# A change to a kernel

A Trainium2 kernel in raw Bass. Each change is traced through the code before it is run; then its result is given, and at the end why.

## The kernel

This version passes the check below. Parts that the changes do not touch are left out, as marked.

~~~python
import concourse.bass as bass
from concourse import mybir
from contextlib import ExitStack
F32 = mybir.dt.float32
F32R = mybir.dt.float32r
ACT = mybir.ActivationFunctionType
ALU = mybir.AluOpType
AX = mybir.AxisListType.X
P = 128
BATCH, LATENTS, DIM = 32, 64, 256
KEYS = 1601
TOK = BATCH * LATENTS
TT = TOK // P
# ... lines 14 to 23 left out
BANK = 512
# ... lines 25 to 40 left out
LN_GROUPS = TOK // BANK
GT = TT // LN_GROUPS
def nothing(engine, g):
    pass
def normalize_and_transpose(nc, tag, x_tok, xn, xn_T, ident, sp_start=None, pool_start=None,
                            pe_before=nothing, act_before=nothing, dve_before=nothing, pe_after=nothing):
# ... lines 47 to 59 left out
        block = ctx.enter_context(nc.Block())
        if sp_start is not None:
            @block.sync
            def _(sp):
                sp_start(sp)
        if pool_start is not None:
            @block.gpsimd
            def _(pool):
                pool_start(pool)
# ... lines 69 to 135 left out
        block = ctx.enter_context(nc.Block())
        @block.sync
        def _(sp):
            sp.dma_start(s.x_tok[:, :, :], d.x.rearrange("(t p) d -> p t d", p=P)).then_inc(loaded, 16)
            sp.wait_ge(loaded, 16)
        @block.gpsimd
        def _(pool):
            nc.gpsimd.memset(s.ident[:, :], 0.0).then_inc(filled, 1)
            pool.wait_ge(filled, 1)
            nc.gpsimd.affine_select(out=s.ident[:, :], in_=s.ident[:, :], compare_op=ALU.not_equal, fill=1.0,
                                    base=0, pattern=[[-1, P]], channel_multiplier=1).then_inc(filled, 1)
def project_queries(nc, d, s, xn_T):
    with ExitStack() as ctx:
# ... lines 149 to 153 left out
        banks = [ctx.enter_context(nc.psum_tensor(f"q_bank{i}", [P, BANK], F32)) for i in range(4)]
        loaded = ctx.enter_context(nc.semaphore("q_loaded"))
        mask_made = ctx.enter_context(nc.semaphore("mask_made"))
        hi_made = ctx.enter_context(nc.semaphore("weights_hi_made"))
        projected = ctx.enter_context(nc.semaphore("q_projected"))
        copied = ctx.enter_context(nc.semaphore("q_copied"))
        block = ctx.enter_context(nc.Block())
        @block.sync
        def _(sp):
            for dst, src in ((wq, d.W_Q), (wk, d.W_K), (wv, d.W_V)):
                sp.dma_start(dst[:, :, :], src.rearrange("(k p) n -> p k n", p=P)).then_inc(loaded, 16)
            sp.dma_start(bq[:, :], column_tiles(d.b_Q), allow_slow_non_contiguous=True).then_inc(loaded, 16)
            sp.dma_start(s.bk[:, :], column_tiles(d.b_K), allow_slow_non_contiguous=True).then_inc(loaded, 16)
        @block.gpsimd
        def _(pool):
            nc.gpsimd.memset(s.one[:, :], 1.0)
            nc.gpsimd.memset(tile_mask[:, :], 1.0).then_inc(mask_made, 1)
            pool.wait_ge(mask_made, 1)
            nc.gpsimd.affine_select(out=tile_mask[:, :], in_=tile_mask[:, :], compare_op=ALU.is_ge,
                                    fill=0.0, base=0, pattern=[[-HD, HPM]], channel_multiplier=1) \
                .then_inc(mask_made, 1)
            pool.wait_ge(mask_made, 2)
            nc.gpsimd.affine_select(out=tile_mask[:, :], in_=tile_mask[:, :], compare_op=ALU.is_ge,
                                    fill=0.0, base=HD - 1, pattern=[[HD, HPM]], channel_multiplier=-1) \
                .then_inc(mask_made, 1)
            pool.wait_ge(mask_made, 3)
            nc.gpsimd.tensor_tensor(s.head_mask[:, :], tile_mask[:, 0:HPG], tile_mask[:, HPG:HPM], ALU.add) \
                .then_inc(mask_made, 1)
# ... lines 182 to 202 left out
        def _(pe):
            pe.wait_ge(loaded, 80)
            n = 0
            for m in range(KD):
                for c in range(TOK // BANK):
                    if n >= 4:
                        pe.wait_ge(copied, 2 * (n - 3))
                    for k in range(KD):
                        last = nc.tensor.matmul(banks[n % 4][:, :], wq[:, k, m * P:(m + 1) * P],
                                                xn_T[:, k, c * BANK:(c + 1) * BANK],
                                                start=(k == 0), stop=(k == KD - 1))
                    last.then_inc(projected, 1)
                    n += 1
        @block.scalar
        def _(act):
            n = 0
            for m in range(KD):
                for c in range(TOK // BANK):
                    act.wait_ge(projected, n + 1)
                    for g in (2 * m, 2 * m + 1):
                        natural, other = lo_side(g), hi_side(g)
                        nc.scalar.activation(s.queries[natural, g, c * BANK:(c + 1) * BANK], banks[n % 4][natural, :],
                                             ACT.Identity, bias=bq[natural, m:m + 1]).then_inc(copied, 1)
                    n += 1
# ... lines 227 to 252 left out
        def sb(name, shape, dt=F32):
            return ctx.enter_context(nc.sbuf_tensor(name, shape, dt))
        def sem(name):
            return ctx.enter_context(nc.semaphore(name))
# ... lines 257 to 291 left out
        block = ctx.enter_context(nc.Block())
        NC = len(CHUNKS)
        n_v = sum(u is not None and u[0] == "v" for u in UNITS)
        pairs = (batches - 1) // 2
# ... lines 296 to 303 left out
        def _(sp):
            def load(b):
                for c, (start, size) in enumerate(CHUNKS):
                    g = b * NC + c
                    if not isinstance(b, int) or g >= 2:
                        sp.wait_ge(lo_split, g - 1)
                    sp.dma_start(s.ctx_whole[c % 2][:, :, 0:size],
                                 d.ctx_T[bass.ds(b, 1), :, start:start + size]
                                 .rearrange("a (k p) s -> p (a k) s", p=P)).then_inc(ctx_loaded[c % 2], 16)
            load(0)
            with sp.Fori(1, batches) as b:
                load(b)
# ... lines 316 to 335 left out
            def split(b, c):
                n = even(CHUNKS[c][1])
                pool.wait_ge(hi_split, b * NC + c + 1)
                nc.gpsimd.tensor_tensor(ctx_lo[c % 2][:, :, 0:n], s.ctx_whole[c % 2][:, :, 0:n],
                                        ctx_hi[c % 2][:, :, 0:n].bitcast(F32), ALU.subtract).then_inc(lo_split, 1)
# ... lines 341 to 376 left out
            def split(b, c):
                g = b * NC + c
                n = even(CHUNKS[c][1])
                dve.wait_ge(ctx_loaded[c % 2], (b * (NC // 2) + c // 2 + 1) * 16)
                if not isinstance(b, int) or g >= 2:
                    before = LAST_OF_CHUNK[c - 2] + (NU if c >= 2 else 0)
                    dve.wait_ge(unit_done, (b - 1) * NU + before + 1)
                nc.vector.tensor_copy(ctx_hi[c % 2][:, :, 0:n], s.ctx_whole[c % 2][:, :, 0:n]) \
                    .then_inc(hi_split, 1)
# ... lines 386 to 613 left out
    def sb(name, shape, dt=F32):
        return ctx.enter_context(nc.sbuf_tensor(name, shape, dt))
# ... lines 616 to 623 left out
def attention_output(nc, d, s, xn, xn_T):
    with ExitStack() as ctx:
        def sb(name, shape, dt=F32):
            return ctx.enter_context(nc.sbuf_tensor(name, shape, dt))
        def sem(name):
            return ctx.enter_context(nc.semaphore(name))
        G = HEADS // 4
        SPREAD_RING, OUTS_RING = 2, 3
# ... lines 632 to 641 left out
        spread = [ctx.enter_context(nc.psum_tensor(f"o_spread{i}", [P, PAIR, G * LATENTS], F32)) for i in range(SPREAD_RING)]
        outs = [ctx.enter_context(nc.psum_tensor(f"o_outs{i}", [P, BANK], F32)) for i in range(OUTS_RING)]
        loaded, cleared, sums_loaded = sem("o_loaded"), sem("o_cleared"), sem("o_sums_loaded")
# ... lines 645 to 648 left out
        projected, added, bias_added = sem("o_projected"), sem("o_added"), sem("o_bias_added")
# ... lines 650 to 663 left out
        def act_start(act):
            act.dma_start(bo[:, :], d.b_O.rearrange("(a n) -> a n", a=1).to_broadcast([P, DIM])).then_inc(loaded, 16)
            act.wait_ge(cleared, 2)
            for j in range(4):
                rows = slice(32 * j, 32 * j + HD)
# ... lines 669 to 679 left out
        def pool_start(pool):
# ... lines 681 to 685 left out
            nc.gpsimd.affine_select(out=row_of[:, :, :], in_=row_of[:, :, :], compare_op=ALU.not_equal, fill=1.0,
                                    base=0, pattern=[[-1, P], [0, 32]], channel_multiplier=1) \
# ... lines 688 to 692 left out
        def spread_inverses(pe, c):
            for t in range(CT * c, CT * (c + 1)):
                if t >= SPREAD_RING:
                    pe.wait_ge(divided, t + 1 - SPREAD_RING)
                for i in range(PAIR):
                    b = PAIR * t + i
                    last = nc.tensor.matmul(spread[t % SPREAD_RING][:, i, :],
# ... lines 700 to 702 left out
        def project(pe, c):
            pe.wait_ge(biased, G * (c + 1))
            for t in range(CT * c, CT * (c + 1)):
                if t >= OUTS_RING:
                    pe.wait_ge(added, t + 1 - OUTS_RING)
                for g in range(G):
                    last = nc.tensor.matmul(outs[t % OUTS_RING][:, 0:DIM], mixed_T[:, g, t * P:(t + 1) * P], wo[:, g, :],
# ... lines 710 to 745 left out
BC_COLS = 96
NCH = TOK // BANK
def ssm_weights(nc, ctx, s):
    def sb(name, shape):
        return ctx.enter_context(nc.sbuf_tensor(name, shape, F32))
# ... lines 751 to 773 left out
def ssm_projections(nc, d, s, xn_T):
    with ExitStack() as ctx:
        def sb(name, shape, dt=F32):
            return ctx.enter_context(nc.sbuf_tensor(name, shape, dt))
        def sem(name):
            return ctx.enter_context(nc.semaphore(name))
        BANKS, RING, ZRING = 8, 6, 4
# ... lines 781 to 786 left out
        banks = [ctx.enter_context(nc.psum_tensor(f"s_bank{i}", [P, BANK], F32)) for i in range(BANKS)]
        cleared, filled = sem("s_cleared"), sem("s_filled")
# ... lines 789 to 794 left out
        block = ctx.enter_context(nc.Block())
# ... lines 796 to 799 left out
        def _(sp):
            sp.wait_ge(xp_done, NCH)
            for i in range(2):
                sp.dma_start(d.bc[i, :, :], xp[32 * (i + 1):32 * (i + 1) + STATE, :]).then_inc(bc_stored, 16)
            for n in range(PIECES):
                m, cols = piece(n)
                sp.wait_ge(z_done, n + 1)
                sp.dma_start(d.z[m, :, cols], z[n % ZRING][:, :]).then_inc(z_stored[n % ZRING], 16)
            for i in range(ZRING):
                sp.wait_ge(z_stored[i], 16 * PIECES // ZRING)
            sp.wait_ge(bc_stored, 32)
        @block.gpsimd
        def _(pool):
            def lose(n):
                m, cols = piece(n)
                pool.wait_ge(rounded, n + 1)
                nc.gpsimd.tensor_tensor(lost[n % RING][:, :], s.delta[:, m, cols], lost[n % RING][:, :],
                                        ALU.subtract).then_inc(lost_ready, 1)
            for n in range(RING):
                lose(n)
            for n in range(PIECES):
                m, cols = piece(n)
                pool.wait_ge(dt_done, n + 1)
                nc.gpsimd.tensor_tensor(s.dtx[:, m, cols], s.delta[:, m, cols], s.xs[:, m, cols], ALU.mult)
                if n + RING < PIECES:
                    lose(n + RING)
        @block.tensor
        def _(pe):
# ... lines 828 to 838 left out
            def from_tokens(n, m, cols):
                out = bank(n)
                for k in range(KD):
                    last = nc.tensor.matmul(out[:, :], s.win[:, k, m * P:(m + 1) * P], xn_T[:, k, cols],
# ... lines 843 to 846 left out
            for c in range(NCH):
# ... lines 848 to 850 left out
                for k in range(KI):
                    last = nc.tensor.matmul(out[0:BC_COLS, :], s.wx[:, k, :], s.xs[:, k, cols],
# ... lines 853 to 927 left out
def ssm_scan(nc, d, s):
    with ExitStack() as ctx:
        def sb(name, shape, dt=F32):
            return ctx.enter_context(nc.sbuf_tensor(name, shape, dt))
        def sem(name):
            return ctx.enter_context(nc.semaphore(name))
# ... lines 934 to 945 left out
        y_added, y_done = sem("y_added"), sem("y_done")
        a_signed, wout_loaded = sem("a_signed"), sem("wout_loaded")
        block = ctx.enter_context(nc.Block())
# ... lines 949 to 979 left out
        def _(act):
            act.wait_ge(a_signed, 1)
            act.wait_ge(da_cut, KI)
            for half in range(HALVES):
                def decay(n, par, r):
                    for k in range(KI):
                        at_least(act, h_done, r + k + 1 - KI)
                        nc.scalar.activation(by_batch(da[k])[:, :, 1:],
                                             by_batch(s.delta[:, k, half * HALF:(half + 1) * HALF])[:, :, 1:],
                                             ACT.Exp, scale=s.a[:, k, bass.ds(n, 1)]).then_inc(da_done, 1)
                each_state(act, half, decay)
        @block.gpsimd
        def _(pool):
            for i in range(KI):
                nc.gpsimd.memset(by_batch(da[i])[:, :, 0:1], 0.0).then_inc(da_cut, 1)
            for half in range(HALVES):
                def terms(n, par, r):
                    pool.wait_ge(b_loaded[par], loads(half, n, par))
                    for k in range(KI):
                        at_least(pool, h_done, r + k + 1 - KI)
                        nc.gpsimd.tensor_tensor(dbx[k], s.dtx[:, k, half * HALF:(half + 1) * HALF],
                                                b_all[par][:, :], ALU.mult).then_inc(dbx_done, 1)
                each_state(pool, half, terms)
        @block.vector
        def _(dve):
            def scan(r, k):
# ... lines 1006 to 1008 left out
                nc.vector.tensor_tensor_scan(h[k][:, :], da[k], dbx[k], 0.0,
                                             ALU.mult, ALU.add).then_inc(h_done, 1)
# ... lines 1011 to 1017 left out
            nc.vector.tensor_scalar(s.a[:, :, :], s.a[:, :, :], -1.0, None, ALU.mult).then_inc(a_signed, 1)
            dve.wait_ge(da_cut, KI)
            for half in range(HALVES):
# ... lines 1021 to 1029 left out
                for k in range(KI):
# ... lines 1031 to 1034 left out
                    nc.vector.scalar_tensor_tensor(yk, s.xs[:, k, cols], s.dp[:, k:k + 1], y[k][:, :],
                                                   ALU.mult, ALU.add).then_inc(y_added, 1)
                    dve.wait_ge(y_added, out + 1)
                    dve.wait_ge(z_loaded[out % 2], 16 * (out // 2 + 1))
                    nc.vector.tensor_tensor(yk, yk, z[out % 2][:, :], ALU.mult).then_inc(y_done, 1)
        @block.tensor
        def _(pe):
            for half in range(HALVES):
                def add_up(n, par, r):
                    for k in range(KI):
# ... lines 1045 to 1047 left out
                        for c in range(HALF // BANK):
                            cols = slice(c * BANK, (c + 1) * BANK)
                            last = nc.tensor.matmul(y[k][:, cols], s.ident[:, :], hc[k % 2][:, cols],
                                                    start=(isinstance(n, int) and n == 0),
                                                    stop=(isinstance(n, int) and n == STATE - 1))
                        last.then_inc(summed, 1)
# ... lines 1054 to 1058 left out
def at_least(engine, semaphore, value):
    if not isinstance(value, int) or value > 0:
        engine.wait_ge(semaphore, value)
def ssm_output(nc, d, s, xn, xn_T, logits_bank):
    with ExitStack() as ctx:
        RING = 3
        banks = [ctx.enter_context(nc.psum_tensor(f"out_bank{i}", [P, BANK], F32)) for i in range(RING)]
        rw = ctx.enter_context(nc.sbuf_tensor("rw", [P, KD, EXPERTS], F32))
        rw_loaded = ctx.enter_context(nc.semaphore("rw_loaded"))
        projected = ctx.enter_context(nc.semaphore("out_projected"))
        added = ctx.enter_context(nc.semaphore("out_added"))
        bias_added = ctx.enter_context(nc.semaphore("out_bias_added"))
# ... lines 1071 to 1076 left out
        def pe_before(pe, g):
            for t in range(g * GT, (g + 1) * GT):
                if t >= RING:
                    pe.wait_ge(added, t + 1 - RING)
                for k in range(KI):
                    last = nc.tensor.matmul(banks[t % RING][:, 0:DIM], s.y[:, k, t * P:(t + 1) * P], s.wout[:, k, :],
                                            start=(k == 0), stop=(k == KI - 1))
                last.then_inc(projected, 1)
# ... lines 1085 to 1090 left out
        def dve_before(dve, g):
            for t in range(g * GT, (g + 1) * GT):
                dve.wait_ge(bias_added, t + 1)
                dve.wait_ge(projected, t + 1)
                nc.vector.tensor_tensor(s.x_tok[:, t, :], s.x_tok[:, t, :], banks[t % RING][:, 0:DIM], ALU.add) \
                    .then_inc(added, 1)
            dve.wait_ge(added, (g + 1) * GT)
        normalize_and_transpose(nc, "ln3", s.x_tok, xn, xn_T, s.ident, sp_start=sp_start, pool_start=pool_start,
                                pe_before=pe_before, dve_before=dve_before, pe_after=pe_after)
# ... lines 1100 to 1108 stand in the diff
        def sem(name):
            return ctx.enter_context(nc.semaphore(name))
        E = EXPERTS
        zeros = sb("zeros", [P, DIM])
# ... lines 1113 to 1121 left out
        before = sb("before", [P, TT, E, E])
        same = sb("same", [P, TT, E, E])
# ... lines 1124 to 1131 left out
        passed = sb("passed", [P, BLOCKS, E])
        block_f = sb("block_f", [P, BLOCKS])
# ... lines 1134 to 1146 stand in the diff
        chosen_ready = sem("chosen_ready")
        counted = sem("r_counted")
        block = ctx.enter_context(nc.Block())
# ... lines 1150 to 1159 stand in the diff
            nc.gpsimd.memset(earlier[:, :], 1.0).then_inc(made, 1)
            nc.gpsimd.memset(lower[:, :, :], 1.0).then_inc(made, 1)
            nc.gpsimd.memset(ones[:, :], 1.0).then_inc(made, 1)
            pool.wait_ge(made, 3)
            nc.gpsimd.affine_select(out=earlier[:, :], in_=earlier[:, :], compare_op=ALU.is_gt, fill=0.0,
                                    base=0, pattern=[[1, P]], channel_multiplier=-1).then_inc(made, 1)
            nc.gpsimd.affine_select(out=lower[:, :, :], in_=lower[:, :, :], compare_op=ALU.is_gt, fill=0.0,
                                    base=0, pattern=[[1, E], [-1, E]], channel_multiplier=0).then_inc(made, 1)
            nc.gpsimd.iota(fill_levels[:, :], pattern=[[SLOTS, MAX_NB]], base=0, channel_multiplier=0,
# ... lines 1169 to 1182 stand in the diff
            nc.scalar.activation(coef[:, :, :], coef[:, :, :], ACT.Exp).then_inc(exped, 1)
        @block.vector
        def _(dve):
            done = [0]
            def then(instruction):
                done[0] += 1
                instruction.then_inc(step, 1)
                dve.wait_ge(step, done[0])
            def over(a, shape):
                axes = "p t e" if len(a.shape) == 3 else "p t"
                return a.rearrange(f"{axes[:-1]}({axes[-1]} a) -> {axes} a", a=1).to_broadcast(shape)
            def across(a, shape):
                if len(a.shape) == 3:
                    return a.rearrange("p t (a e) -> p t a e", a=1).to_broadcast(shape)
# ... lines 1197 to 1203 stand in the diff
            nc.vector.tensor_tensor(coef[:, :, :], L, over(top[:, :], te), ALU.subtract).then_inc(shifted, 1)
            nc.vector.tensor_tensor(before[:, :, :, :], across(L, tee), over(L, tee), ALU.is_gt)
            then(nc.vector.tensor_tensor(same[:, :, :, :], across(L, tee), over(L, tee), ALU.is_equal))
            then(nc.vector.tensor_tensor(same[:, :, :, :], same[:, :, :, :],
                                         lower[:, :, :].rearrange("p (a i) j -> p a i j", a=1).to_broadcast(tee), ALU.mult))
# ... lines 1209 to 1233 left out
            then(nc.vector.tensor_scalar(start[:, :], start[:, :], float(SLOTS), None, ALU.mult))
            then(nc.vector.tensor_tensor(place[:, :, :], counts[:, 0:TT, :], across(start[:, :], te), ALU.add))
            then(nc.vector.tensor_tensor(place[:, :, :], place[:, :, :],
                                         prefix_bank[:, :].rearrange("p (t e) -> p t e", e=E), ALU.add))
            FAR = float(BLOCKS * SLOTS)
# ... lines 1239 to 1250 stand in the diff
        def sem(name):
            return ctx.enter_context(nc.semaphore(name))
# ... lines 1253 to 1263 left out
        rows = [sb(f"rows{i}", [P, ST, DIM]) for i in range(2)]
# ... lines 1265 to 1267 left out
        h_hi = sb("h_hi", [P, KF, SLOTS], F32R)
        h_lo = sb("h_lo", [P, KF, SLOTS], F32R)
        y = [sb(f"y_out{i}", [P, ST, DIM]) for i in range(2)]
        up = [ctx.enter_context(nc.psum_tensor(f"up{i}", [P, BANK], F32)) for i in range(QUARTERS)]
# ... lines 1272 to 1278 stand in the diff
        w1_hi_done, w1_split, w2_hi_done, w2_split = (
            sem("w1_hi_done"), sem("w1_split"), sem("w2_hi_done"), sem("w2_split"))
        b1_chosen = sem("b1_chosen")
        rows_turned, x_hi_done, x_split = sem("rows_turned"), sem("x_hi_done"), sem("x_split")
        up_done, gelu_done, h_hi_done, h_split = sem("up_done"), sem("gelu_done"), sem("h_hi_done"), sem("h_split")
# ... lines 1284 to 1290 stand in the diff
                body(i * 2 + 2, 0, True)
                body(i * 2 + 3, 1, True)
            for j in range(2 * pairs + 2, BLOCKS):
                body(j, j % 2, j + 1 < BLOCKS)
        @block.sync
        def _(sp):
            def load(j, par, more):
                e = sp.value_load(s.block_expert[0:1, bass.ds(j, 1)], min_val=0, max_val=EXPERTS - 1)
                at_least(sp, w1_split, j - 1)
                at_least(sp, w2_split, j - 1)
                sp.dma_start(w1[par][:, :, :], d.w1_T[bass.ds(e, 1), :, :].rearrange("a (k p) f -> p (a k) f", p=P)) \
# ... lines 1302 to 1332 stand in the diff
                if part == 0:
                    dve.wait_ge(w_loaded[par], (j - par) * 16 + 32)
                    at_least(dve, down_done, (j - 1) * ST)
# ... lines 1336 to 1341 left out
                elif part == 2:
                    dve.wait_ge(w2_hi_done, j + 1)
                    nc.vector.tensor_tensor(w2_lo[par][:, :, :], w2[par][:, :, :], w2_hi[par][:, :, :].bitcast(F32),
                                            ALU.subtract).then_inc(w2_split, 1)
                else:
# ... lines 1347 to 1353 stand in the diff
                    nc.vector.tensor_copy(h_hi[:, part, :], hidden[:, part, :]).then_inc(h_hi_done, 1)
                    dve.wait_ge(h_hi_done, j * QUARTERS + q + 1)
                    nc.vector.tensor_tensor(h_lo[:, part, :], hidden[:, part, :], h_hi[:, part, :].bitcast(F32),
                                            ALU.subtract).then_inc(h_split, 1)
# ... lines 1358 to 1368 stand in the diff
            each_block(dve, compute)
        @block.scalar
        def _(act):
# ... lines 1372 to 1381 stand in the diff
                    q, i = divmod(f, FQ)
                    if i == 0:
                        act.wait_ge(up_done, j * QUARTERS + q + 1)
                    nc.scalar.activation(hidden[:, f, :], up[q][:, i * SLOTS:(i + 1) * SLOTS], ACT.Gelu,
# ... lines 1386 to 1402 stand in the diff
                        last = nc.tensor.transpose(turned[:, (k * ST + t) * P:(k * ST + t + 1) * P],
                                                   rows[par][:, t, k * P:(k + 1) * P], s.ident[:, :])
                last.then_inc(rows_turned, 1)
            def compute(j, par, more):
                pe.wait_ge(w1_split, j + 1)
                pe.wait_ge(x_split, j + 1)
                for f in range(KF):
# ... lines 1410 to 1415 left out
                    for n, (w, x, k) in enumerate(parts):
                        last = nc.tensor.matmul(up[q][:, i * SLOTS:(i + 1) * SLOTS], w[par][:, k, cols], x[par][:, k, :],
                                                start=(n == 0), stop=(n == len(parts) - 1))
                    if i == FQ - 1:
                        last.then_inc(up_done, 1)
# ... lines 1421 to 1424 left out
                for f in range(KF):
# ... lines 1426 to 1428 left out
                    for t in range(ST):
                        for n, (h, w) in enumerate(((h_hi, w2_hi), (h_hi, w2_lo), (h_lo, w2_hi))):
                            last = nc.tensor.matmul(down[t][:, 0:DIM], h[:, f, t * P:(t + 1) * P], w[par][:, f, :],
                                                    start=(f == 0 and n == 0), stop=(f == KF - 1 and n == 2))
                        if f == KF - 1:
                            last.then_inc(down_done, 1)
            turn(0, 0)
# ... lines 1436 to 1470 stand in the diff
            return ctx.enter_context(nc.sbuf_tensor(name, shape, dt))
        x_tok, ident = sb("x_tok", [P, TT, DIM]), sb("ident", [P, P])
        with ExitStack() as inner:
# ... lines 1474 to 1476 left out
            with ExitStack() as first:
                xn_T = first.enter_context(nc.sbuf_tensor("xn_T1", [P, KD, TOK], F32))
                xn = first.enter_context(nc.sbuf_tensor("xn1", [P, TT, DIM], F32))
                normalize_and_transpose(nc, "ln1", x_tok, xn, xn_T, ident)
                project_queries(nc, d, s, xn_T)
            attention(nc, d, s)
# ... lines 1483 to 1489 stand in the diff
                inner.enter_context(nc.sbuf_tensor("dp", [P, KI], F32))
            ssm_weights(nc, inner, s)
            xn_T = inner.enter_context(nc.sbuf_tensor("xn_T", [P, KD, TOK], F32))
            attention_output(nc, d, s, xn, xn_T)
            s.xs = inner.enter_context(nc.sbuf_tensor("xs", [P, KI, TOK], F32))
            with ExitStack() as scanned:
# ... lines 1496 to 1500 left out
                s.dbx = [xn[:, 4 * k:4 * k + 4, :].rearrange("p t n -> p (t n)") for k in range(KI)]
                s.wout = s.win[:, 0, :].rearrange("p (k n) -> p k n", k=KI)
                s.bout = s.win[:, 1, 0:DIM]
# ... lines 1504 to 1511 stand in the diff
    names = dict(W_Q="xattn_W_Q", b_Q="xattn_b_Q", W_K="xattn_W_K", b_K="xattn_b_K", W_V="xattn_W_V",
# ... lines 1513 to 1523 left out
def build(nc, shapes):
    def array(name):
        return nc.dram_tensor(f"in_{name}", shapes[name], F32, kind="ExternalInput").ap()
# ... lines 1527 to 1534 left out
    d.w1_T, d.b1_T, d.w2_T, d.b2 = array("w1_T"), array("b1_T"), array("w2_T"), array("b2")
# ... lines 1536 to 1543 stand in the diff
    import concourse.bacc as bacc
    from concourse.bass_utils import run_bass_kernel_spmd
# ... lines 1546 to 1550 left out
~~~

## The check

Each version is built for the chip and then run in the instruction-level simulator with its race detector on. The run must end, and the outputs must be finite and agree with the reference within bounds. A version can fail by a data race, a semaphore race, a deadlock, NaN or inf, wrong values, a read of memory that it has not written, or a refusal by the build. The simulator fills memory that was never written with NaN and refuses most reads of bytes that still belong to an earlier tile.

## Change 1, to the kernel above

~~~diff
--- before.py
+++ after.py
@@ -1100,9 +1100,10 @@
 SLOTS = 256
 BLOCKS = (2 * TOK + EXPERTS * (SLOTS - 1)) // SLOTS
 ST = SLOTS // P
+SLOT_TILES = BLOCKS * ST
 MAX_NB = TOK // SLOTS
 U32 = mybir.dt.uint32
-def route(nc, d, s, logits_bank):
+def route(nc, d, s, xn, logits_bank):
     with ExitStack() as ctx:
         def sb(name, shape, dt=F32):
             return ctx.enter_context(nc.sbuf_tensor(name, shape, dt))
@@ -1134,13 +1135,24 @@
         place = sb("place", [P, TT, E])
         masked = sb("masked", [P, TT, E])
         hit = sb("hit", [P, TT, E])
-        row_f = sb("row_f", [P, TT])
+        slot = sb("slot", [P, 2 * TT])
+        tile_starts = sb("tile_starts", [P, SLOT_TILES + 1])
+        reached = sb("reached", [P, 2 * TT, SLOT_TILES + 1])
+        in_tile = sb("in_tile", [P, 2 * TT, SLOT_TILES])
+        tile_count = sb("tile_count", [P, 2 * TT])
+        in_row = sb("in_row", [P, 2 * TT, P])
+        row_index = sb("row_index", [P, P])
+        token_row = sb("token_row", [P, 2 * TT])
+        empty_row = sb("empty_row", [P, 1])
+        empty = sb("empty", [P, SLOT_TILES])
+        slots_bank = ctx.enter_context(nc.psum_tensor("slots_bank", [P, SLOT_TILES], F32))
         prefix_bank = ctx.enter_context(nc.psum_tensor("r_prefix", [P, TT * E], F32))
         total_bank = ctx.enter_context(nc.psum_tensor("r_total", [P, TT * E], F32))
         loaded = sem("r_loaded")
         made = sem("r_made")
         zeros_made = sem("r_zeros_made")
-        cleared = sem("rows_cleared")
+        rows_stored = sem("rows_stored")
+        in_tile_ready, in_row_ready, slots_found = sem("in_tile_ready"), sem("in_row_ready"), sem("slots_found")
         step = sem("r_step")
         shifted = sem("r_shifted")
         exped = sem("r_exp")
@@ -1150,10 +1162,12 @@
         @block.sync
         def _(sp):
             sp.dma_start(rb[:, :], d.router_b.rearrange("(a e) -> a e", a=1).to_broadcast([P, E])).then_inc(loaded, 16)
+            for i in range(2):
+                sp.dma_start(d.rows[0:2 * TOK, :].rearrange("(t p i) n -> p t i n", p=P, i=2)[:, :, i, :], xn[:, :, :]) \
+                    .then_inc(rows_stored, 16)
             sp.wait_ge(zeros_made, 1)
-            sp.dma_start(d.rows.rearrange("(s p) n -> p s n", p=P),
-                         zeros[:, :].rearrange("p (a n) -> p a n", a=1).to_broadcast([P, BLOCKS * ST, DIM])) \
-                .then_inc(cleared, 16)
+            sp.dma_start(d.rows[2 * TOK:2 * TOK + P, :], zeros[:, :]).then_inc(rows_stored, 16)
+            sp.wait_ge(rows_stored, 48)
         @block.gpsimd
         def _(pool):
             nc.gpsimd.memset(zeros[:, :], 0.0).then_inc(zeros_made, 1)
@@ -1169,14 +1183,28 @@
                            allow_small_or_imprecise_dtypes=True).then_inc(made, 1)
             nc.gpsimd.iota(block_index[:, :], pattern=[[1, BLOCKS]], base=0, channel_multiplier=0,
                            allow_small_or_imprecise_dtypes=True).then_inc(made, 1)
-            pool.wait_ge(cleared, 16)
+            nc.gpsimd.iota(tile_starts[:, :], pattern=[[P, SLOT_TILES + 1]], base=0, channel_multiplier=0,
+                           allow_small_or_imprecise_dtypes=True).then_inc(made, 1)
+            nc.gpsimd.iota(row_index[:, :], pattern=[[1, P]], base=0, channel_multiplier=0,
+                           allow_small_or_imprecise_dtypes=True).then_inc(made, 1)
+            nc.gpsimd.iota(token_row[:, :].rearrange("p (i t) -> p i t", i=2), pattern=[[1, 2], [2 * P, TT]], base=1,
+                           channel_multiplier=2, allow_small_or_imprecise_dtypes=True).then_inc(made, 1)
+            nc.gpsimd.iota(empty_row[:, :], pattern=[[0, 1]], base=2 * TOK + 1, channel_multiplier=1,
+                           allow_small_or_imprecise_dtypes=True).then_inc(made, 1)
         @block.tensor
         def _(pe):
-            pe.wait_ge(made, 7)
+            pe.wait_ge(made, 11)
             pe.wait_ge(chosen_ready, 1)
             flat = chosen[:, :, :].rearrange("p t e -> p (t e)")
             nc.tensor.matmul(prefix_bank[:, :], earlier[:, :], flat, start=True, stop=True)
             nc.tensor.matmul(total_bank[:, :], ones[:, :], flat, start=True, stop=True).then_inc(counted, 1)
+            pe.wait_ge(in_tile_ready, 1)
+            for a in range(2 * TT):
+                if a % 8 == 0:
+                    pe.wait_ge(in_row_ready, a // 8 + 1)
+                last = nc.tensor.matmul(slots_bank[:, :], in_row[:, a, :], in_tile[:, a, :],
+                                        start=(a == 0), stop=(a == 2 * TT - 1))
+            last.then_inc(slots_found, 1)
         @block.scalar
         def _(act):
             act.wait_ge(shifted, 1)
@@ -1197,7 +1225,7 @@
                 return a.rearrange("p (a e) -> p a e", a=1).to_broadcast(shape)
             tee, te = [P, TT, E, E], [P, TT, E]
             dve.wait_ge(loaded, 16)
-            dve.wait_ge(made, 7)
+            dve.wait_ge(made, 11)
             L = logits[:, :, :]
             then(nc.vector.tensor_tensor(L, logits_bank[:, :].rearrange("p (t e) -> p t e", e=E), across(rb[:, :], te), ALU.add))
             then(nc.vector.tensor_reduce(top[:, :], L, AX, ALU.max))
@@ -1239,12 +1267,29 @@
             for i, (away, pick) in enumerate(((FAR, ALU.min), (-FAR, ALU.max))):
                 then(nc.vector.tensor_scalar(masked[:, :, :], chosen[:, :, :], -away, away, ALU.mult, ALU.add))
                 then(nc.vector.tensor_tensor(masked[:, :, :], masked[:, :, :], place[:, :, :], ALU.add))
-                then(nc.vector.tensor_reduce(row_f[:, :], masked[:, :, :], AX, pick))
-                nc.vector.tensor_copy(s.row[:, i, :], row_f[:, :])
-                then(nc.vector.tensor_tensor(hit[:, :, :], masked[:, :, :], over(row_f[:, :], te), ALU.is_equal))
+                slot_i = slot[:, i * TT:(i + 1) * TT]
+                then(nc.vector.tensor_reduce(slot_i, masked[:, :, :], AX, pick))
+                then(nc.vector.tensor_tensor(hit[:, :, :], masked[:, :, :], over(slot_i, te), ALU.is_equal))
                 then(nc.vector.tensor_tensor(hit[:, :, :], hit[:, :, :], coef[:, :, :], ALU.mult))
-                then(nc.vector.tensor_reduce(s.weight[:, i, :], hit[:, :, :], AX, ALU.add))
-def experts(nc, d, s, xn):
+                nc.vector.tensor_reduce(s.weight[:, i, :], hit[:, :, :], AX, ALU.add)
+            at = [P, 2 * TT, SLOT_TILES + 1]
+            then(nc.vector.tensor_tensor(reached[:, :, :], over(slot[:, :], at), across(tile_starts[:, :], at), ALU.is_ge))
+            nc.vector.tensor_reduce(tile_count[:, :], reached[:, :, :], AX, ALU.add)
+            then(nc.vector.tensor_tensor(in_tile[:, :, :], reached[:, :, 0:SLOT_TILES], reached[:, :, 1:SLOT_TILES + 1],
+                                         ALU.subtract))
+            then(nc.vector.scalar_tensor_tensor(slot[:, :], tile_count[:, :], -float(P), slot[:, :], ALU.mult, ALU.add))
+            nc.vector.tensor_scalar(slot[:, :], slot[:, :], float(P), None, ALU.add).then_inc(step, 1)
+            done[0] += 1
+            nc.vector.tensor_tensor(in_tile[:, :, :], in_tile[:, :, :],
+                                    over(token_row[:, :], [P, 2 * TT, SLOT_TILES]), ALU.mult).then_inc(in_tile_ready, 1)
+            dve.wait_ge(step, done[0])
+            for a in range(0, 2 * TT, 8):
+                nc.vector.tensor_tensor(in_row[:, a:a + 8, :], over(slot[:, a:a + 8], [P, 8, P]),
+                                        across(row_index[:, :], [P, 8, P]), ALU.is_equal).then_inc(in_row_ready, 1)
+            dve.wait_ge(slots_found, 1)
+            then(nc.vector.tensor_scalar(empty[:, :], slots_bank[:, :], 0.0, empty_row[:, 0:1], ALU.is_equal, ALU.mult))
+            nc.vector.scalar_tensor_tensor(s.slot_row[:, :], slots_bank[:, :], -1.0, empty[:, :], ALU.add, ALU.add)
+def experts(nc, d, s):
     with ExitStack() as ctx:
         def sb(name, shape, dt=F32):
             return ctx.enter_context(nc.sbuf_tensor(name, shape, dt))
@@ -1272,7 +1317,9 @@
         turned = ctx.enter_context(nc.psum_tensor("turned", [P, BANK], F32))
         down = [ctx.enter_context(nc.psum_tensor(f"down{i}", [P, BANK], F32)) for i in range(ST)]
         biases_loaded = sem("biases_loaded")
-        scattered = sem("scattered")
+        rows_in = [sb(f"rows_in{i}", [P, ST], U32) for i in range(2)]
+        rows_out = [sb(f"rows_out{i}", [P, ST], U32) for i in range(2)]
+        rows_in_chosen = sem("rows_in_chosen")
         w_loaded = [sem(f"w_loaded{i}") for i in range(2)]
         rows_loaded = [sem(f"rows_loaded{i}") for i in range(2)]
         y_stored = [sem(f"y_stored{i}") for i in range(2)]
@@ -1284,7 +1331,7 @@
         down_done, y_done = sem("down_done"), sem("y_done2")
         block = ctx.enter_context(nc.Block())
         def each_block(engine, body):
-            pairs = (BLOCKS - 3) // 2
+            pairs = (BLOCKS - 5) // 2
             body(0, 0, True)
             body(1, 1, True)
             with engine.Fori(0, pairs) as i:
@@ -1302,31 +1349,47 @@
                     .then_inc(w_loaded[par], 16)
                 sp.dma_start(w2[par][:, :, :], d.w2_T[bass.ds(e, 1), :, :].rearrange("a (k p) n -> p (a k) n", p=P)) \
                     .then_inc(w_loaded[par], 16)
-                if isinstance(j, int) and j == 0:
-                    sp.wait_ge(scattered, 16 * 2 * TT)
-                at_least(sp, rows_turned, j - 1)
-                sp.dma_start(rows[par][:, :, :], d.rows[bass.ds(j * SLOTS, SLOTS), :]
-                             .rearrange("(t p) n -> p t n", p=P)).then_inc(rows_loaded[par], 16)
             sp.dma_start(b1_all[:, :, :], d.b1_T.rearrange("e p k -> p e k")).then_inc(biases_loaded, 16)
             sp.dma_start(b2_all[:, :, :], d.b2.rearrange("(a e) n -> a e n", a=1).to_broadcast([P, EXPERTS, DIM])) \
                 .then_inc(biases_loaded, 16)
             each_block(sp, load)
+        def is_block(j):
+            return not isinstance(j, int) or j < BLOCKS
         @block.gpsimd
         def _(pool):
-            def split(j, par, more):
+            def gather(j, par):
+                for t in range(ST):
+                    nc.gpsimd.indirect_dma_start(rows[par][:, t, :], None, d.rows,
+                                                 bass.IndirectOffsetOnAxis(rows_in[par][:, t:t + 1], 0)) \
+                        .then_inc(rows_loaded[par], 16)
+            def store(j, par):
+                for t in range(ST):
+                    nc.gpsimd.indirect_dma_start(d.results, bass.IndirectOffsetOnAxis(rows_out[par][:, t:t + 1], 0),
+                                                 y[par][:, t, :], None).then_inc(y_stored[par], 16)
+            def split(j, par):
                 pool.wait_ge(w1_hi_done, j + 1)
                 nc.gpsimd.tensor_tensor(w1_lo[par][:, :, :], w1[par][:, :, :], w1_hi[par][:, :, :].bitcast(F32),
                                         ALU.subtract).then_inc(w1_split, 1)
-            def scatter(t):
-                for i in range(2):
-                    nc.gpsimd.indirect_dma_start(d.rows, bass.IndirectOffsetOnAxis(s.row[:, i, t:t + 1], 0),
-                                                 xn[:, t, :], None).then_inc(scattered, 16)
-            for t in range(TT // 2):
-                scatter(t)
-            split(0, 0, True)
-            for t in range(TT // 2, TT):
-                scatter(t)
-            each_block(pool, lambda j, par, more: None if isinstance(j, int) and j == 0 else split(j, par, more))
+            def beside(j, par, more):
+                if is_block(j + 2):
+                    pool.wait_ge(rows_in_chosen, j + 3)
+                    pool.wait_ge(rows_turned, j + 1)
+                at_least(pool, y_done, j * ST)
+                if more:
+                    split(j + 1, 1 - par)
+                if is_block(j + 2):
+                    gather(j + 2, par)
+                if not isinstance(j, int) or j > 0:
+                    store(j - 1, 1 - par)
+            pool.wait_ge(rows_in_chosen, 2)
+            gather(0, 0)
+            gather(1, 1)
+            split(0, 0)
+            each_block(pool, beside)
+            pool.wait_ge(y_done, BLOCKS * ST)
+            store(BLOCKS - 1, (BLOCKS - 1) % 2)
+            for par in range(2):
+                pool.wait_ge(y_stored[par], 16 * ST * ((BLOCKS + 1 - par) // 2))
         @block.vector
         def _(dve):
             def prepare(j, par, part):
@@ -1347,7 +1410,11 @@
                     dve.wait_ge(x_hi_done, j + 1)
                     nc.vector.tensor_tensor(x_lo[par][:, :, :], turned[:, :].rearrange("p (k n) -> p k n", k=KD),
                                             x_hi[par][:, :, :].bitcast(F32), ALU.subtract).then_inc(x_split, 1)
+            def choose_rows_in(j, par):
+                nc.vector.tensor_copy(rows_in[par][:, :], s.slot_row[:, bass.ds(j * ST, ST)]).then_inc(rows_in_chosen, 1)
             def compute(j, par, more):
+                if is_block(j + 2):
+                    choose_rows_in(j + 2, par)
                 for q in range(QUARTERS):
                     dve.wait_ge(gelu_done, (j * QUARTERS + q + 1) * FQ)
                     part = slice(q * FQ, (q + 1) * FQ)
@@ -1358,11 +1425,14 @@
                     if more:
                         prepare(j + 1, 1 - par, q)
                 e = dve.value_load(s.block_expert[0:1, bass.ds(j, 1)], min_val=0, max_val=EXPERTS - 1)
-                at_least(dve, y_stored[par], (j - par) * 8)
+                at_least(dve, y_stored[par], (j - par) // 2 * 16 * ST if isinstance(j, int) else (j - par) * (8 * ST))
+                nc.vector.tensor_copy(rows_out[par][:, :], s.slot_row[:, bass.ds(j * ST, ST)])
                 for t in range(ST):
                     dve.wait_ge(down_done, j * ST + t + 1)
                     nc.vector.tensor_tensor(y[par][:, t:t + 1, :], down[t][:, 0:DIM].rearrange("p (a n) -> p a n", a=1),
                                             b2_all[:, bass.ds(e, 1), :], ALU.add).then_inc(y_done, 1)
+            choose_rows_in(0, 0)
+            choose_rows_in(1, 1)
             dve.wait_ge(biases_loaded, 32)
             for part in range(4):
                 prepare(0, 0, part)
@@ -1372,10 +1442,6 @@
             def rows_hi(j, par):
                 act.wait_ge(rows_turned, j + 1)
                 nc.scalar.copy(x_hi[par][:, :, :], turned[:, :].rearrange("p (k n) -> p k n", k=KD)).then_inc(x_hi_done, 1)
-            def store(j, par):
-                act.wait_ge(y_done, (j + 1) * ST)
-                act.dma_start(d.results[bass.ds(j * SLOTS, SLOTS), :].rearrange("(t p) n -> p t n", p=P), y[par][:, :, :]) \
-                    .then_inc(y_stored[par], 16)
             def compute(j, par, more):
                 act.wait_ge(b1_chosen, j + 1)
                 for f in range(KF):
@@ -1386,17 +1452,12 @@
                                          bias=b1[par][:, f:f + 1]).then_inc(gelu_done, 1)
                 if more:
                     rows_hi(j + 1, 1 - par)
-                if not isinstance(j, int) or j > 0:
-                    store(j - 1, 1 - par)
             rows_hi(0, 0)
             each_block(act, compute)
-            store(BLOCKS - 1, (BLOCKS - 1) % 2)
-            for par in range(2):
-                act.wait_ge(y_stored[par], 16 * ((BLOCKS + 1 - par) // 2))
         @block.tensor
         def _(pe):
             def turn(j, par):
-                pe.wait_ge(rows_loaded[par], (j - par) * 8 + 16)
+                pe.wait_ge(rows_loaded[par], (j - par) * (8 * ST) + 16 * ST)
                 at_least(pe, x_split, j)
                 for k in range(KD):
                     for t in range(ST):
@@ -1436,35 +1497,34 @@
             each_block(pe, compute)
 def combine(nc, d, s):
     with ExitStack() as ctx:
-        RING = 8
-        fetched = [ctx.enter_context(nc.sbuf_tensor(f"fetched{i}", [P, DIM], F32)) for i in range(RING)]
-        fetched_sem = [ctx.enter_context(nc.semaphore(f"fetched_sem{i}")) for i in range(RING)]
+        fetched = [ctx.enter_context(nc.sbuf_tensor(f"fetched{g}", [P, GT, 2, DIM], F32)) for g in range(LN_GROUPS)]
+        fetched_sem = [ctx.enter_context(nc.semaphore(f"fetched_sem{g}")) for g in range(LN_GROUPS)]
         added = ctx.enter_context(nc.semaphore("c_added"))
         stored = ctx.enter_context(nc.semaphore("stored"))
         block = ctx.enter_context(nc.Block())
-        @block.gpsimd
-        def _(pool):
-            for n in range(2 * TT):
-                t, i = divmod(n, 2)
-                at_least(pool, added, n - RING + 1)
-                nc.gpsimd.indirect_dma_start(fetched[n % RING][:, :], None, d.results,
-                                             bass.IndirectOffsetOnAxis(s.row[:, i, t:t + 1], 0)) \
-                    .then_inc(fetched_sem[n % RING], 16)
+        results = d.results[0:2 * TOK, :].rearrange("(t p i) n -> p t (i n)", p=P, i=2)
+        @block.sync
+        def _(sp):
+            for g in range(LN_GROUPS):
+                sp.dma_start(fetched[g][:, :, :, :].rearrange("p t i n -> p t (i n)"), results[:, g * GT:(g + 1) * GT, :]) \
+                    .then_inc(fetched_sem[g], 16)
+            for g in range(LN_GROUPS):
+                sp.wait_ge(added, 2 * GT * (g + 1))
+                sp.dma_start(d.out[g * BANK:(g + 1) * BANK, :].rearrange("(t p) n -> p t n", p=P),
+                             s.x_tok[:, g * GT:(g + 1) * GT, :]).then_inc(stored, 16)
+            sp.wait_ge(stored, 16 * LN_GROUPS)
         @block.vector
         def _(dve):
-            for n in range(2 * TT):
-                t, i = divmod(n, 2)
-                dve.wait_ge(fetched_sem[n % RING], 16 * (n // RING + 1))
-                at_least(dve, added, n)
-                nc.vector.scalar_tensor_tensor(s.x_tok[:, t, :], fetched[n % RING][:, :], s.weight[:, i, t:t + 1],
-                                               s.x_tok[:, t, :], ALU.mult, ALU.add).then_inc(added, 1)
-        @block.sync
-        def _(sp):
-            for t in range(0, TT, 4):
-                sp.wait_ge(added, 2 * (t + 4))
-                sp.dma_start(d.out[t * P:(t + 4) * P, :].rearrange("(t p) n -> p t n", p=P), s.x_tok[:, t:t + 4, :]) \
-                    .then_inc(stored, 16)
-            sp.wait_ge(stored, 16 * (TT // 4))
+            for g in range(LN_GROUPS):
+                dve.wait_ge(fetched_sem[g], 16)
+                for i in range(2):
+                    if i > 0:
+                        dve.wait_ge(added, 2 * GT * g + GT)
+                    for t in range(GT):
+                        x = s.x_tok[:, g * GT + t, :]
+                        nc.vector.scalar_tensor_tensor(x, fetched[g][:, t, i, :],
+                                                       s.weight[:, i, g * GT + t:g * GT + t + 1], x,
+                                                       ALU.mult, ALU.add).then_inc(added, 1)
 def perceiver(nc, d):
     with ExitStack() as ctx:
         def sb(name, shape, dt=F32):
@@ -1483,7 +1543,7 @@
         s = Names()
         s.x_tok, s.ident = x_tok, ident
         xn = sb("xn", [P, TT, DIM])
-        s.row, s.weight = sb("row", [P, 2, TT], U32), sb("weight", [P, 2, TT])
+        s.weight, s.slot_row = sb("weight", [P, 2, TT]), sb("slot_row", [P, BLOCKS * ST], U32)
         s.block_expert = sb("block_expert", [P, BLOCKS], U32)
         with ExitStack() as inner:
             s.a, s.dp = inner.enter_context(nc.sbuf_tensor("a", [P, KI, STATE], F32)), \
@@ -1504,8 +1564,8 @@
                 ssm_scan(nc, d, s)
             logits_bank = inner.enter_context(nc.psum_tensor("logits_bank", [P, TT * EXPERTS], F32))
             ssm_output(nc, d, s, xn, xn_T, logits_bank)
-            route(nc, d, s, logits_bank)
-        experts(nc, d, s, xn)
+            route(nc, d, s, xn, logits_bank)
+        experts(nc, d, s)
         combine(nc, d, s)
 def laid_out(inputs):
     import numpy as np
@@ -1536,8 +1596,8 @@
     d.mixed = nc.dram_tensor("scratch_mixed", (BATCH, P, DIM), F32).ap()
     d.z = nc.dram_tensor("scratch_z", (KI, P, TOK), F32).ap()
     d.bc = nc.dram_tensor("scratch_bc", (2, STATE, TOK), F32).ap()
-    d.rows = nc.dram_tensor("scratch_rows", (BLOCKS * SLOTS, DIM), F32).ap()
-    d.results = nc.dram_tensor("scratch_results", (BLOCKS * SLOTS, DIM), F32).ap()
+    d.rows = nc.dram_tensor("scratch_rows", (2 * TOK + P, DIM), F32).ap()
+    d.results = nc.dram_tensor("scratch_results", (2 * TOK + P, DIM), F32).ap()
     d.out = nc.dram_tensor("out", (TOK, DIM), F32, kind="ExternalOutput").ap()
     perceiver(nc, d)
 def kernel(**inputs):
~~~

### Trace

**Step 1, the hunks.**
- Sizes: `SLOT_TILES = BLOCKS * ST`. ST = 2, TOK = 2048, TT = 16, GT = 4, LN_GROUPS = 4. EXPERTS is not printed; 8 is used for trips, giving BLOCKS = 23 and SLOT_TILES = 46.
- route buffers: `slot`, `tile_starts`, `reached`, `in_tile`, `tile_count`, `in_row`, `row_index`, `token_row`, `empty_row`, `empty`, PSUM `slots_bank`, and new semaphores.
- route sync: two DMAs of `xn` and one of zeros into `d.rows`; wait 48.
- route pool: four iotas, `made` 7 to 11.
- route tensor: 32 matmuls into `slots_bank`.
- route vector: tile and row one-hots, then `s.slot_row`.
- experts: gathers and indirect stores on Pool, `rows_in`, `rows_out`, `rows_in_chosen`, new pair count; ACT stores and the SP row load removed.
- combine: plain loads by group.
- perceiver/build: `s.row` dropped, `slot_row` added, scratch shapes now 4224 rows.

**Step 2, d.rows contents.** `"(t p i) n -> p t i n"` maps row 256t + 2p + i to token 128t + p, so rows 2·token and 2·token+1 hold that token. Zeros fill rows 4096..4223. The three writes are disjoint. `zeros_made` precedes the third, and `sp.wait_ge(rows_stored, 48)` takes the full count of all three.

**Step 3, iotas.** `token_row` at a = 16i + t is 1 + 2p + i + 256t, the row plus one. `empty_row` is 4097 + p. Counts: three memsets, two selects, two old iotas and four new ones give 11, which both PE and DVE await. No new iota reads another Pool output, so the core-to-core hazard is absent.

**Step 4, tile arithmetic.** `reached` is slot >= 128s for s = 0..46. Slot 300 gives ones at s = 0, 1, 2, so `tile_count` is 3 and `in_tile` is one at s = 2. Then slot = 300 - 384 + 128 = 44. Slots stay below 5888, so s = 46 is never reached. Shapes are [P,32,47] and [P,32,46]; `over` and `across` each take their two-axis branch.

**Step 5, is `tile_count` complete when read?** Its reduce has no increment. The next instruction goes through `then`, and the strict FIFO of the Vector queue puts the reduce ahead of the awaited one, with an intervening operation too. The `+ float(P)` update raises `step`, `done[0]` is advanced by hand, and `dve.wait_ge(step, done[0])` stands before the first `in_row`. The `in_tile` multiply between them reads data already awaited. The weight reduce reads `hit`; its next writer comes three awaited instructions later.

**Step 6, matmuls.** PE waits for `in_tile_ready` 1 and for `in_row_ready` 1, 2, 3, 4 at a = 0, 8, 16, 24. Output [128,46] uses 184 bytes per partition. Only a = 0 starts the group, and no other matmul interrupts it. If the small PSUM tensors share a bank, a collision would need DVE to read it during these matmuls. DVE's reads of logits and prefix are before `in_tile_ready`, and its next PSUM read follows `slots_found`. Each output has at most one nonzero product, 1.0 times an integer up to 4096, which is finite and exact in fp32.

**Step 7, slot_row.** Filled: value - 1 is the row. Empty: 0 - 1 + 4097 + p = 4096 + p, below 4224. Each instruction has one PSUM tensor input; the pointer scalar and `empty` lie in SBUF; `then` orders `empty`. The final write has no increment, and the next reader is in the following block. Whether block exit drains the engine is not printed; that is a residual assumption.

**Step 8, the loop split.** pairs = 9 covers j = 2..19, then 20, 21, 22 are integers. Inside the loop j + 2 is at most 21, so treating it as a block is right. At 20 `gather(22, 0)` runs; at 21 and 22 there is none. `choose_rows_in` runs for 0, 1 and then 2..22, so `rows_in_chosen` >= j + 3 names block j + 2.

**Step 9, gather buffers.** `gather(2,0)` waits for `rows_turned` 1, so rows[0] is free. A gather gives 32; PE waits (j - par)·16 + 32: 32 at j = 0, 64 at 2, 352 + 32 = 384 at 22, twelve gathers. The next gather of a parity follows the previous turn, so counts do not mix. Could DVE overwrite `rows_in[par]` while gather(j) reads it? Before compute(j), DVE passed `x_hi_done` j + 1, which follows ACT's `rows_turned` j + 1, which follows PE's full `rows_loaded` count. The gather has ended.

**Step 10, stores.** DVE writes `rows_out[par]` and then the two adds; Pool's `y_done` >= j·ST covers them before `store(j-1)`. Reuse at j = 2 waits 32, at j = 10 waits 160, at 22 waits 352: eleven earlier stores. The end waits are 384 and 352, for twelve and eleven blocks.

**Step 11, cycles.** beside(j) waits for the start of compute(j), turn(j) and the end of compute(j-1), then `w1_hi_done` j + 2. That copy is in prepare(j+1), whose weight load needs splits through j - 1. Compute(j) needs split(j), gather(j+1) and store(j-2), all in beside(j-1) or earlier. At the start both gathers precede split(0), and DVE chooses both rows first. No cycle appears. For `w1_lo`, prepare(j+1) awaited `down_done` j·ST, so block j - 1 has finished with it.

**Step 12, dump rows.** Can two stores hit the same DRAM bytes? Yes: 5888 - 4096 = 1792 slots are empty, and an empty slot in partition p always goes to row 4096 + p. Within one DMA the partitions differ, so indices are unique, as the Trainium skill's "DMA: Bandwidth & Descriptors" demands. Across t = 0 and t = 1 of a wholly empty block, both stores write those rows with no wait between, and that page says one queue does not order them. `combine` reads only `d.results[0:2 * TOK, :]`, so values are safe. Whether the detector compares actual indirect rows is not shown. This stays open as the main risk.

**Step 13, combine.** The view gives each partition both results of token 128t + p; `fetched` holds 32 KiB in all. Each has its own semaphore at 16. At g = 1, i = 1 waits 12, which is 8 + 4, before touching x_tok again. Output waits for 8, 16, 24, 32. Weight index i matches slot group i. Pool awaited every store before this block.

**Step 14, space.** route grows about 29 KiB; its total cannot be formed from the printed lines. experts grows by under 1 KiB.

**Step 15, weighing.** No wrong value, cycle or unwritten read was found. The riskiest new ordinary access is the `rows_in` overwrite, closed by DVE's `dve.wait_ge(x_hi_done, j + 1)`. The unordered dump-row writes could be reported as a data race, yet nothing reads those bytes. The forecast is a pass, with that race as the chief alternative.

Verdict before the run: it passes the check (chance of passing: 68 in 100).

### Result

The version failed with a data race.

~~~text
RaceCondition: Single-core race (core 0)
WRITE(scratch_results) without proper synchronization with prior op WRITE(scratch_results) that updates y_stored1 to 48, but this WRITE only waited on y_stored1 >= 32. Both are SDMA packets (numbered per (queue, engine) ring, over the whole run, in the order their producers registered them): prior is packet #20 on SWDGE queue 0 (qPoolDynamic) engine 0; current is packet #21 on SWDGE queue 0 (qPoolDynamic) engine 0: same ring (engine 0), but no packet from #20 up to (not including) #21 carries DMB or WB, and a bit on the later packet itself orders nothing before it. Remedy: DMB or WB on the ear [cut]
Prior Instruction I-8088 :  PL DMACopy out=[dt.float32@scratch_results_set:[[256, 4224], [1, 256]]] in=[dt.float32@y_out1_set:[[512, 128], [1, 256]], dt.uint32@rows_out1_set:[[2, 128], [1, 1]], R[Pool_last_index_8086]] queue=qPoolDynamic mode=Copy oob_is_err=True cce_op=AluOpType.bypass single_packet=False ant_dge_precooked=False  update:S[y_stored1]+=16
Current Instruction I-8091 :  PL DMACopy out=[dt.float32@scratch_results_set:[[256, 4224], [1, 256]]] in=[dt.float32@y_out1_set+256:[[512, 128], [1, 256]], dt.uint32@rows_out1_set+1:[[2, 128], [1, 1]], R[Pool_last_index_8089]] queue=qPoolDynamic mode=Copy oob_is_err=True cce_op=AluOpType.bypass single_packet=False ant_dge_precooked=False  update:S[y_stored1]+=16
~~~

## Trying a fix

Step 12 found this: `y_stored1` to 48 is block 3's t = 0 store; the current t = 1 write waited only for 32. Both reach `4096 + p` rows, as can adjacent blocks. Each empty slot needs its own result row; clamped gathers still need one zero row, without new waits.

~~~diff
--- before.py
+++ after.py
@@ -1144,5 +1144,4 @@
         row_index = sb("row_index", [P, P])
         token_row = sb("token_row", [P, 2 * TT])
-        empty_row = sb("empty_row", [P, 1])
         empty = sb("empty", [P, SLOT_TILES])
         slots_bank = ctx.enter_context(nc.psum_tensor("slots_bank", [P, SLOT_TILES], F32))
@@ -1190,5 +1189,5 @@
             nc.gpsimd.iota(token_row[:, :].rearrange("p (i t) -> p i t", i=2), pattern=[[1, 2], [2 * P, TT]], base=1,
                            channel_multiplier=2, allow_small_or_imprecise_dtypes=True).then_inc(made, 1)
-            nc.gpsimd.iota(empty_row[:, :], pattern=[[0, 1]], base=2 * TOK + 1, channel_multiplier=1,
+            nc.gpsimd.iota(empty[:, :], pattern=[[P, SLOT_TILES]], base=2 * TOK + 1, channel_multiplier=1,
                            allow_small_or_imprecise_dtypes=True).then_inc(made, 1)
         @block.tensor
@@ -1288,5 +1287,5 @@
                                         across(row_index[:, :], [P, 8, P]), ALU.is_equal).then_inc(in_row_ready, 1)
             dve.wait_ge(slots_found, 1)
-            then(nc.vector.tensor_scalar(empty[:, :], slots_bank[:, :], 0.0, empty_row[:, 0:1], ALU.is_equal, ALU.mult))
+            then(nc.vector.scalar_tensor_tensor(empty[:, :], slots_bank[:, :], 0.0, empty[:, :], ALU.is_equal, ALU.mult))
             nc.vector.scalar_tensor_tensor(s.slot_row[:, :], slots_bank[:, :], -1.0, empty[:, :], ALU.add, ALU.add)
 def experts(nc, d, s):
@@ -1412,5 +1411,6 @@
                                             x_hi[par][:, :, :].bitcast(F32), ALU.subtract).then_inc(x_split, 1)
             def choose_rows_in(j, par):
-                nc.vector.tensor_copy(rows_in[par][:, :], s.slot_row[:, bass.ds(j * ST, ST)]).then_inc(rows_in_chosen, 1)
+                nc.vector.tensor_scalar(rows_in[par][:, :], s.slot_row[:, bass.ds(j * ST, ST)], float(2 * TOK), None,
+                                        ALU.min).then_inc(rows_in_chosen, 1)
             def compute(j, par, more):
                 if is_block(j + 2):
@@ -1598,5 +1598,5 @@
     d.bc = nc.dram_tensor("scratch_bc", (2, STATE, TOK), F32).ap()
     d.rows = nc.dram_tensor("scratch_rows", (2 * TOK + P, DIM), F32).ap()
-    d.results = nc.dram_tensor("scratch_results", (2 * TOK + P, DIM), F32).ap()
+    d.results = nc.dram_tensor("scratch_results", (2 * TOK + SLOT_TILES * P, DIM), F32).ap()
     d.out = nc.dram_tensor("out", (TOK, DIM), F32, kind="ExternalOutput").ap()
     perceiver(nc, d)
~~~

An empty slot in tile s now stores to row 4096 + 128s + p, so no two stores share bytes. With 46 tiles the largest index is 9983, inside 9984 rows and exact in fp32. Gathers clamp to zero row 4096. The `made` count stays 11 and SBUF does not grow. The remaining risks are the builder's treatment of a U32 minimum with a float immediate and a second fault hidden behind this race. Chance of passing: 83 in 100.

The patched version passed the check.

The pass confirms that separate result rows for empty slots end the reported race, and that the build takes the U32 minimum. It is a cure without added waits; the patched version was not run on a chip. "Each empty slot needs its own result row" is too strong, since waits between the stores would also serve. Given up are 127 zero rows of `d.rows`, still written but read by no gather, and a smaller `d.results`.

## Why change 1 failed

The deciding rule comes from the message: with no wait covering the earlier DMA, the writes of two packets of one ring are unordered unless the earlier packet, or one between them, carries DMB or WB. The Trainium skill's "DMA: Bandwidth & Descriptors" agrees that one queue does not order two DMAs.

The patched version still issues both stores back to back on the same tensor and passes, so the checker compares actual rows. On a chip the write order would be open too, but `combine` reads only `d.results[0:2 * TOK, :]`, so this output would not be harmed. Before the change, each block stored to its own range.

The trace in hindsight. Step 12 found the fault, then step 15 discounted it: "The unordered dump-row writes could be reported as a data race, yet nothing reads those bytes." The check fails any data race, whether or not the bytes are read. Step 12 left open whether actual indirect rows are compared; either way of comparing, by row or by whole tensor, would have flagged this pair, so that doubt could not favour a pass.

Step 12 was also too narrow in naming only "a wholly empty block". Two tiles need only an empty slot in the same partition, as in a block with few tokens. Stores of neighbouring blocks can collide as well, because `beside` does not wait for `y_stored`. With 1792 empty slots and 128 dump rows, each dump row is named 14 times on average, so a clash was close to certain.

The other counts hold on recount: 384 and 352 for the end waits, 9 loop pairs, and `made` at 11. All of these but `made`, and also the 46 tiles, the 1792 empty slots and the index 9983, rest on `EXPERTS` being 8, which the printed lines do not give.

To carry over. When a scatter sends padding slots to shared dump rows, check that no two DMAs name the same row unless their writes are ordered. Indices unique within each DMA are not enough for the race check, even if nobody reads those rows.
